# A change to a kernel

A Trainium2 kernel in raw Bass. Each change is traced through the code before it is run; then its result is given, and at the end why.

## The inputs

The reference program's inputs, by name, type and shape:

~~~text
x: float32 [4, 512, 256]
ctx_1024: float32 [4, 512, 256]
itok_BxS2_4_31999: int32 [4, 512]
ctxb_2048x64: float32 [4, 512, 64]
mask_1xS2_bf0: bool [1, 512]
L0_xattn_m_norm_w: float32 [256]
L0_xattn_in_proj_w: float32 [256, 1288]
L0_xattn_conv_w: float32 [768, 4]
L0_xattn_conv_b: float32 [768]
L0_xattn_dt_bias: float32 [8]
L0_xattn_A_log: float32 [8]
L0_xattn_D_skip: float32 [8]
L0_xattn_gnorm_w: float32 [512]
L0_xattn_out_proj_w: float32 [512, 256]
L0_xattn_ca_ln_w: float32 [256]
L0_xattn_ca_ln_b: float32 [256]
L0_xattn_Wq: float32 [256, 256]
L0_xattn_Wk: float32 [256, 256]
L0_xattn_Wv: float32 [256, 256]
L0_xattn_Wo: float32 [256, 256]
L1_xattn_W_q: float32 [256, 128]
L1_xattn_W_k: float32 [256, 128]
L1_xattn_W_v: float32 [256, 128]
L1_xattn_W_o: float32 [128, 256]
L1_xattn_w1: float32 [256, 256]
L1_xattn_b1: float32 [256]
L1_xattn_w2: float32 [256, 256]
L1_xattn_b2: float32 [256]
L2_xattn_q_norm_g: float32 [256]
L2_xattn_q_norm_b: float32 [256]
L2_xattn_kv_norm_g: float32 [256]
L2_xattn_kv_norm_b: float32 [256]
L2_xattn_Wq: float32 [256, 256]
L2_xattn_Wk: float32 [256, 256]
L2_xattn_Wv: float32 [256, 256]
L2_xattn_Wo: float32 [256, 256]
L2_xattn_bo: float32 [256]
L3_xattn_A: float32 [64, 64]
L3_xattn_Bmat: float32 [256, 64]
L3_xattn_Cmat: float32 [64, 256]
L3_xattn_W_in: float32 [256, 256]
L3_xattn_b_in: float32 [256]
L3_xattn_W_qkv: float32 [768, 256]
L3_xattn_b_qkv: float32 [768]
L3_xattn_W_o: float32 [256, 256]
L3_xattn_b_o: float32 [256]
L3_xattn_W_prog: float32 [256, 64]
L3_xattn_b_prog: float32 [256]
L3_xattn_g1: float32 [256]
L3_xattn_beta1: float32 [256]
L3_xattn_g2: float32 [256]
L3_xattn_beta2: float32 [256]
~~~

## The kernel

This version passes the check below. Parts that the changes do not touch are left out, as marked.

~~~python
from contextlib import ExitStack
import numpy as np
import concourse.bass as bass
from concourse import mybir
F32 = mybir.dt.float32
BF16 = mybir.dt.bfloat16
I32 = mybir.dt.int32
ALU = mybir.AluOpType
ACT = mybir.ActivationFunctionType
AX = mybir.AxisListType.X
P = 128
NB = 4
T = 512
D = 256
KD = D // P
NCH = T // P
NT = NB * NCH
EPS = 1e-5
DI = 512
NST = 128
HM = 8
HP = DI // HM
XBC = DI + 2 * NST
XG = XBC // P
CONV = 4
S3 = 64
class Layer:
    def __init__(self, name, heads, dh, kgroup, vcol):
        self.name, self.heads, self.dh = name, heads, dh
        self.width = heads * dh
        self.groups = self.width // P
        self.scale = float(dh) ** -0.5
        self.quads = heads // 4
        self.kgroup, self.vcol = kgroup, vcol
    def key_group(self, q):
        return q if self.dh == 32 else q // 2
    def head(self, q, g):
        return 4 * q + g if self.dh == 32 else 8 * (q // 2) + 2 * g + q % 2
L0 = Layer("L0", 8, 32, 0, 0)
L1 = Layer("L1", 8, 16, 2, 256)
L2 = Layer("L2", 16, 16, 3, 384)
L3 = Layer("L3", 8, 32, 5, 640)
LAYERS = (L0, L1, L2, L3)
KG = sum(l.groups for l in LAYERS)
VW = sum(l.width for l in LAYERS)
STAGES = [(c, li, b) for c in range(NCH) for li in range(4) for b in range(NB)]
NS = len(STAGES)
QUADS = [(G, q) for G, (c, li, b) in enumerate(STAGES) for q in range(LAYERS[li].quads)]
NQ = len(QUADS)
TURN = NQ // NCH
FIRST_QUAD = [min(i for i, (g, _) in enumerate(QUADS) if g == G) for G in range(NS)]
OCTETS = [(G, w) for G, (c, li, b) in enumerate(STAGES) for w in range(LAYERS[li].quads // 2)]
OCTET_AT = {gw: o for o, gw in enumerate(OCTETS)}
def last_quad(G):
    return FIRST_QUAD[G] + LAYERS[STAGES[G][1]].quads - 1
def turn_side(G):
    c, li, b = STAGES[G]
    return c * NB + b + 1
SCAN_FIRST = 15
SCAN_AT = {}
# ... lines 61 to 64 left out
def pack_plan():
    sizes = [
# ... lines 67 to 77 left out
        ("wq3", KD * 256), ("wo3", KD * 256), ("bq3", KD), ("bo3", 256),
        ("win3", KD * 256), ("bin3", KD), ("bmat3", KD * S3), ("g32", KD), ("b32", KD),
        ("at3", S3), ("cmat3", 256),
        ("eyeb", NB),
    ]
# ... lines 83 to 87 left out
PLAN, NPACK = pack_plan()
CUTS = [0, PLAN["tri_le"][0], PLAN["wq0"][0], NPACK]
def after_steps(li):
    step = dict(rd=0, rdT=1, on=2, wo=2, add=3)
    step.update({0: dict(tp=3), 1: dict(f_tp=3, f_xT=4, f_h=4, bias=5, f_relu=5, f_o=5, stats=6, nrm=7, tp=7),
                 2: dict(gelu=4, stats=5, nrm=6, tp=6), 3: dict(bias=2, stats=3, nrm=4, tp=4)}[li])
    tp = step["tp"]
    step.update(xT=tp + 1, q=tp + 1, qT=tp + 2, u_hT=tp + 2, u_u=tp + 2, u_out=tp + 3)
    return step
NEXT = 5
def next_steps(since, tp):
    return dict(stats=since, nrm=since + 1, tp=tp, xT=tp + 1, q=tp + 1, qT=tp + 2)
CHAINS_AT = {}
for _o, (_G, _w) in enumerate(OCTETS):
    CHAINS_AT.setdefault(2 * (FIRST_QUAD[_G] + 2 * _w + 2), []).append(_o)
BEFORE = 12
class Chain:
    def __init__(self, body):
        self.body = body
        self.step = next(body, None)
    def go_on(self, last):
        while self.step is not None and self.step <= last:
            self.step = next(self.body, None)
    def finish(self):
        self.go_on(1000)
def build(nc, x, ctx_in, probs, maskf, pack, kd, vd, out):
    with ExitStack() as stack:
        def sb(name, shape, dt=F32):
            return stack.enter_context(nc.sbuf_tensor(name, shape, dt))
        sems = {}
        def sem(name):
            if name not in sems:
                sems[name] = stack.enter_context(nc.semaphore(name))
            return sems[name]
        W = sb("W", [P, NPACK])
        def w(name, parts=None):
            a, n = PLAN[name]
            v = W[:, a:a + n]
            return v if parts is None else v.rearrange("p (k n) -> p k n", k=parts)
        def col(name, i):
            a, n = PLAN[name]
            return W[:, a + i:a + i + 1]
        def wide(ap, n):
            return ap.unsqueeze(2).to_broadcast([P, ap.shape[1], n])
        RES = sb("RES", [P, NT, D])
        res_by_b = RES[:, :, :].rearrange("p (c b) d -> p c b d", b=NB)
        CX = sb("CX", [P, NT, D])
        XT = CX[:, :, :].rearrange("p a d -> p (a d)").rearrange("p (k b t) -> p k b t", k=KD, b=NB)
        UTraw = sb("UT", [P, (T + 1) * NB])
        SSraw = sb("SS", [P, T * NB])
        R2 = sb("R2", [P, P + 1, NB])
        th3 = sb("th3", [S3, NB])
        UT = UTraw[0:S3, :].rearrange("p (t b) -> p t b", b=NB)
        SS = SSraw[0:S3 + NB, :].rearrange("p (t b) -> p t b", b=NB)
        m_rows = sb("m_rows", [P, T], BF16)
        ones_b = sb("ones_b", [P, P], BF16)
        at2 = sb("at2", [P, P])
        cm = sb("cm", [S3 + NB, D])
        pmT = sb("pmT", [S3, NB])
        negA = sb("negA", [P, HM])
        bq3 = sb("bq3", [P, KD])
# ... lines 149 to 154 left out
            def __init__(self, ap):
                self.ap, self.used = ap, 0
            def take(self, n):
                self.used += n
                assert self.used <= self.ap.shape[1]
                return self.ap[:, self.used - n:self.used]
        a0 = Carve(arena[:, :])
        NX = a0.take(NT * D).rearrange("p (a d) -> p a d", a=NT)
        KS = [a0.take(KG * P).rearrange("p (g n) -> p g n", g=KG) for _ in range(2)]
        VS = [a0.take(VW) for _ in range(2)]
        cT = [[a0.take(KD * P).rearrange("p (k n) -> p k n", k=KD) for _ in range(3)] for _ in range(2)]
        cn = [a0.take(D) for _ in range(2)]
        keep = a0.take(T)
        pb = a0.take(NB * NCH * S3).rearrange("p (b k s) -> p b k s", b=NB, k=NCH)
        early = a0.take(6 * T)[0:1, :]
        m_row = early[:, 0:T]
# ... lines 171 to 176 left out
        NF = 5
# ... lines 178 to 183 left out
            def __init__(self, at, seg, i):
                self.y, self.y2, self.xdt, self.zt, self.xr, self.xw, uT = (at.take(DI) for _ in range(7))
                self.uT = uT.rearrange("p (k n) -> p k n", k=4)
                self.seg = seg.rearrange("p (h n) -> p h n", h=HM)
                self.dec = sb(f"dec{i}", [P, 3, HM])
                self.BG = sb(f"BG{i}", [P, 2, P])
                self.st = sb(f"stm{i}", [P, 4])
# ... lines 191 to 193 left out
        dAm = sb("dAm", [P, HM, P])
        a3 = Carve(arena[:, :])
        kroom = Carve(W[:, PLAN["wk0"][0]:PLAN["kvg2"][0]])
        Ks = [kroom.take(KD * T).rearrange("p (g t) -> p g t", g=KD) for _ in range(4)]
        Vs = [a3.take(NCH * (D + 16)).rearrange("p (k n) -> p k n", k=NCH) for _ in range(4)]
        PT = a3.take(8 * NCH * P).rearrange("p (u k n) -> p u k n", u=8, k=NCH)
        Pr = a3.take(4 * T).rearrange("p (u n) -> p u n", u=4)
        xrow = [a3.take(D) for _ in range(NB)]
        qT = [a3.take(4 * P).rearrange("p (q n) -> p q n", q=4) for _ in range(NB)]
        nrm = [a3.take(D) for _ in range(2)]
        xT = [a3.take(KD * P).rearrange("p (k n) -> p k n", k=KD) for _ in range(2)]
        hT = [a3.take(KD * P).rearrange("p (k n) -> p k n", k=KD) for _ in range(2)]
        orows = [a3.take(D) for _ in range(2)]
        oT = [a3.take(4 * P).rearrange("p (q n) -> p q n", q=4) for _ in range(2)]
        rdw = a3.take(2 * P)
        ov = [a3.take(2 * P) for _ in range(2)]
        ps = stack.enter_context(nc.psum_tensor("ps", [P, 8, 512], F32))
        bank = [[ps[:, 4 * s + i, :] for i in range(4)] for s in range(2)]
        psT = ps[:, 4, :]
        psX = [ps[:, 5, :], ps[:, 6, :]]
        psR = ps[:, 7, :]
        ident = w("ident")
        block = stack.enter_context(nc.Block())
        class Chains:
            def __init__(self, chain_of):
                self.chain_of = chain_of
                self.active = [(Chain(chain_of(None, b)), 5 * (b // 2) - BEFORE) for b in range(NB)]
            def at(self, h):
                for o in CHAINS_AT.get(h, ()):
                    self.active.append((Chain(self.chain_of(o, STAGES[OCTETS[o][0]][2])), h))
                for chain, since in self.active:
                    chain.go_on(h - since)
                self.active = [(chain, since) for chain, since in self.active if chain.step is not None]
        BEFORE_FIRST, AFTER_LAST = range(-BEFORE, 0), range(2 * NQ + 2, 2 * NQ + 14)
        @block.sync
        def _(sp):
# ... lines 230 to 239 left out
            for i in range(3):
                for g in range(4):
                    sp.dma_start(m_rows[32 * g + i:32 * g + i + 1, :], m_part[0:1, i, :]).then_inc(sem("mask_rows"), 16)
            for k in range(NT):
                b, kt = divmod(k, NCH)
# ... lines 245 to 268 left out
        def _(pool):
# ... lines 270 to 272 left out
            pool.memset(Hst[:, :, :], 0.0)
            pool.memset(R2[:, :, :], 0.0)
            pool.memset(at2[:, :], 0.0)
            pool.memset(ones_b[:, :], 1.0).then_inc(sem("zeroed"), 1)
            def root(dst, src, name, n):
                pool.wait_ge(sem(f"{name}_ve"), n)
                nc.gpsimd.tensor_tensor(dst, src, w("neghalf"), ALU.pow).then_inc(sem(f"{name}_rs"), 1)
            pool.wait_ge(sem("par0"), 16)
            for k in range(NT + 2):
                if k < NT:
                    root(st[k % 2][:, 9:10], st[k % 2][:, 8:9], "c", k + 1)
                if k >= NCH and (k - 2) % NCH == NCH - 1:
                    b = (k - 2) // NCH
                    pool.wait_ge(sem("x_ve"), b + 1)
                    nc.gpsimd.tensor_tensor(stx[:, 2, b, :], stx[:, 1, b, :], w("neghalf").to_broadcast([P, NCH]),
                                            ALU.pow).then_inc(sem("x_rs"), 1)
            pool.wait_ge(sem("par_rest"), 32)
# ... lines 290 to 302 left out
            def norm(kind, n, i):
                root(st[i][:, 9:10], st[i][:, 8:9], kind, n)
# ... lines 305 to 324 left out
        def _(act):
            act.wait_ge(sem("par0"), 16)
            act.wait_ge(sem("mod_mm"), 1)
            nc.scalar.copy(pmT[:, :], ps[0:S3, 1, 0:NB]).then_inc(sem("mod_pmT"), 1)
            act.wait_ge(sem("mod_dve"), 7)
            def ctx_ev(k):
                X, s = bank[k % 2], k % 2
                act.wait_ge(sem("c_tpn"), k + 1)
                if k >= 2:
                    act.wait_ge(sem("c_proj"), 4 * (k - 1))
                nc.scalar.copy(cT[s][0].rearrange("p k n -> p (k n)"), X[0][:, 0:D])
                for i, (g, bb) in ((1, ("kvg2", "kvb2")), (2, ("g31", "b31"))):
                    for kk in range(KD):
                        ins = nc.scalar.activation(cT[s][i][:, kk, :], X[0][:, D + kk * P:D + (kk + 1) * P], ACT.Identity,
                                                   bias=col(bb, kk), scale=col(g, kk))
                ins.then_inc(sem("c_ev"), 1)
            def ctx_rows(k):
                X, s = bank[k % 2], k % 2
                act.wait_ge(sem("c_proj"), 4 * k + 2)
                if k >= 2:
                    act.wait_ge(sem(f"c_st{s}"), 32 * (k // 2))
                nc.scalar.copy(KS[s][:, 3:5, :], X[2][:, 0:D].rearrange("p (g n) -> p g n", g=2))
                for g in range(2):
                    nc.scalar.activation(KS[s][:, 5 + g, :], X[2][:, D + g * P:D + (g + 1) * P],
                                         ACT.Identity, bias=col("bk3", g))
                act.wait_ge(sem("c_proj"), 4 * k + 3)
                nc.scalar.copy(VS[s][:, 0:384], X[3][:, 0:384]).then_inc(sem("c_act"), 1)
# ... lines 352 to 367 left out
            def silu(f):
                b, g = divmod(f, XG)
                act.wait_ge(sem("m_fc"), (f + 1) * (CONV - 1))
                nc.scalar.activation(xc[b][:, g, :], acc[f % NF], ACT.Silu).then_inc(sem("m_silu"), 1)
# ... lines 372 to 385 left out
            def masked_dA(k):
                for h in range(HM):
                    ins = nc.scalar.activation(dAm[:, h, :], w("tri_le"), ACT.Identity, scale=dts[:, 11, k, h:h + 1])
                ins.then_inc(sem("m_dAm"), 1)
            act.wait_ge(sem("m_soft"), 19)
            masked_dA(0)
            for k in range(NT + 1):
                r, X = rooms[k % 2], bank[k % 2]
                if k < NT:
                    act.wait_ge(sem("m_rows"), 2 * k + 1)
                    if k >= 2:
                        act.wait_ge(sem("m_Hd"), k - 1)
# ... lines 398 to 403 left out
                    ins.then_inc(sem("m_E"), 1)
                    act.wait_ge(sem("m_rows"), 2 * k + 2)
                    if k >= 2:
                        act.wait_ge(sem("m_state"), k - 1)
# ... lines 408 to 432 left out
            act.wait_ge(sem("m_x1"), NT)
            nc.scalar.copy(SS[S3:, :, :], w("eyeb")[S3:S3 + NB, :].unsqueeze(1).to_broadcast([NB, T, NB])
                           ).then_inc(sem("picks"), 1)
            def evac_xT(name, n, i, g=None, bias=None):
                act.wait_ge(sem(f"{name}_xtp"), n)
                src = psX[i]
                if g is None:
                    nc.scalar.copy(xT[i].rearrange("p k n -> p (k n)"), src[:, 0:D]).then_inc(sem(f"{name}_xT"), 1)
                else:
                    for kk in range(KD):
                        ins = nc.scalar.activation(xT[i][:, kk, :], src[:, kk * P:(kk + 1) * P], ACT.Identity,
                                                   bias=col(bias, kk), scale=col(g, kk))
                    ins.then_inc(sem(f"{name}_xT"), 1)
            def queries(l, n, b, step):
# ... lines 447 to 451 left out
                if l is L3:
                    for gi in range(2):
                        ins = nc.scalar.activation(qT[b][:, gi, :], psX[i][:, D + gi * P:D + (gi + 1) * P], ACT.Identity,
                                                   bias=bq3[:, gi:gi + 1], scale=l.scale)
                else:
                    src = psX[i][:, 0:4 * P] if l is L2 else psX[i][:, D:2 * D]
                    ins = nc.scalar.activation(qT[b][:, 0:l.quads, :].rearrange("p q n -> p (q n)"), src, ACT.Copy,
                                               scale=l.scale)
                ins.then_inc(sem(f"{l.name}_qT"), 1)
            def chain_of(o, b):
# ... lines 462 to 494 left out
                act.wait_ge(sem("u_u"), n)
                nc.scalar.copy(UT[:, c * P + 1:(c + 1) * P + 1, b], psX[i][0:S3, 0:P]).then_inc(sem("u_out"), 1)
                if c + 1 < NCH:
                    yield from queries(L0, n + NB, b, next_steps(NEXT, 7))
            def tanh_step(c, j):
                n = c * P + j
                act.wait_ge(sem("r_z"), n + 1)
                if n:
                    act.wait_ge(sem("r_r"), n)
                nc.scalar.activation(th3[:, :], psR[0:S3, NB * j:NB * (j + 1)], ACT.Tanh,
                                     scale=0.5).then_inc(sem("r_th"), 1)
            def weights_of(Q, a):
                u = 4 * Q + a
                act.wait_ge(sem("u_mx"), 3 * Q + min(a, 2) + 1)
                if Q:
                    act.wait_ge(sem("u_tp"), u - 3)
                nc.scalar.activation(Pr[:, a, :], ps[:, a, :], ACT.Exp, bias=nmax[:, u % 32:u % 32 + 1],
                                     accum_out=den[:, u % 32:u % 32 + 1]).then_inc(sem("u_exp"), 1)
            def keep_turned(Q, a):
                act.wait_ge(sem("u_tp"), 4 * Q + a + 1)
                if Q >= 2:
                    act.wait_ge(sem("u_pv"), Q - 1)
                nc.scalar.copy(PT[:, (4 * Q + a) % 8, :, :].rearrange("p k n -> p (k n)"), psT
                               ).then_inc(sem("u_ev_act"), 1)
            def keep_values(Q):
                G, q = QUADS[Q]
                o = OCTET_AT[G, q // 2]
                act.wait_ge(sem("u_pv"), Q + 1)
                if o >= 2:
                    act.wait_ge(sem("on"), o - 1)
                nc.scalar.copy(ov[o % 2][:, q % 2 * P:(q % 2 + 1) * P], psT[:, 0:P]).then_inc(sem("u_cv"), 1)
            def scan(i):
                if i in SCAN_AT:
                    tanh_step(*SCAN_AT[i])
# ... lines 529 to 555 left out
            for j in range(P):
                act.wait_ge(sem("e_z"), j + 1)
                nc.scalar.activation(R2[0:S3, j + 1, :], psR[0:S3, NB * j:NB * (j + 1)], ACT.Silu).then_inc(sem("e_r"), 1)
        @block.vector
        def _(dve):
# ... lines 561 to 574 left out
            dve.wait_ge(sem("mod_mm"), 2)
            nc.vector.tensor_tensor(cm[S3:, :], ps[S3:S3 + NB, 0, 0:D], w("bprog3")[S3:S3 + NB, :], ALU.add).then_inc(sem("mod_dve"), 1)
            own = dict(stats=0, sums=0)
            def norm_stats(kind, n, i, src):
                own["stats"] += 2
                nc.vector.bn_stats(st[i][:, 0:6], src).then_inc(sem("norm_stats"), 1)
                dve.wait_ge(sem("norm_stats"), own["stats"] - 1)
                nc.vector.bn_aggr(st[i][:, 6:8], st[i][:, 0:6]).then_inc(sem("norm_stats"), 1)
                dve.wait_ge(sem("norm_stats"), own["stats"])
                nc.vector.tensor_scalar(st[i][:, 8:9], st[i][:, 7:8], EPS, None, ALU.add).then_inc(sem(f"{kind}_ve"), 1)
            def norm_rows(kind, n, i, src, dst):
                dve.wait_ge(sem(f"{kind}_rs"), n)
                nc.vector.tensor_scalar(dst, src, st[i][:, 6:7], st[i][:, 9:10], ALU.subtract,
                                        ALU.mult).then_inc(sem(f"{kind}_nrm"), 1)
            def ctx_norm(k):
                if k % NCH == 0:
                    dve.wait_ge(sem(f"cin{k // NCH}"), 16)
                norm_stats("c", k + 1, k % 2, CX[:, k, :])
                if k >= 2:
                    dve.wait_ge(sem("c_tpn"), k - 1)
                norm_rows("c", k + 1, k % 2, CX[:, k, :], cn[k % 2])
            def ctx_keys(k):
                X, s, kt = bank[k % 2], k % 2, k % NCH
                dve.wait_ge(sem("c_proj"), 4 * k + 1)
                if k >= 2:
                    dve.wait_ge(sem(f"c_st{s}"), 32 * (k // 2))
                nc.vector.tensor_tensor(KS[s][:, 0:2, :], X[1][:, 0:256].rearrange("p (g n) -> p g n", g=2),
                                        keep[:, kt * P:(kt + 1) * P].unsqueeze(1).to_broadcast([P, 2, P]), ALU.mult)
                nc.vector.tensor_copy(KS[s][:, 2, :], X[1][:, 256:384]).then_inc(sem("c_keys"), 1)
            def ctx_values(k):
                X, s = bank[k % 2], k % 2
                dve.wait_ge(sem("c_proj"), 4 * k + 4)
                nc.vector.tensor_copy(VS[s][:, 384:640], X[0][:, 0:256])
                dve.wait_ge(sem("c_act"), k + 1)
                nc.vector.tensor_tensor(VS[s][:, 640:896], X[0][:, 256:512], w("bv3"), ALU.add).then_inc(sem("c_dve"), 1)
            def x_square(k):
                b, c = divmod(k, NCH)
                if c == 0:
                    dve.wait_ge(sem(f"xin{b}"), 16)
                nc.vector.tensor_tensor_reduce(out=NX[:, c * NB + b, :], in0=RES[:, c * NB + b, :], in1=RES[:, c * NB + b, :],
                                               scale=1.0, scalar=0.0, op0=ALU.mult, op1=ALU.add,
                                               accum_out=stx[:, 0, b, c:c + 1]).then_inc(sem("x_ss"), 1)
                if c == NCH - 1:
                    dve.wait_ge(sem("x_ss"), k + 1)
                    nc.vector.tensor_scalar(stx[:, 1, b, :], stx[:, 0, b, :], 1.0 / D, EPS, ALU.mult,
                                            ALU.add).then_inc(sem("x_ve"), 1)
            def x_rows(k):
                b, c = divmod(k, NCH)
                dve.wait_ge(sem("x_rs"), b + 1)
                nc.vector.tensor_scalar(NX[:, c * NB + b, :], RES[:, c * NB + b, :], stx[:, 2, b, c:c + 1], None,
                                        ALU.mult).then_inc(sem("x_nrm"), 1)
            def weights():
                dve.wait_ge(sem("par_rest"), 32)
                dve.wait_ge(sem("zeroed"), 1)
                for k in range(4):
                    nc.vector.tensor_scalar(w("outw", 4)[:, k, :], w("outw", 4)[:, k, :], col("gnorm", k), None, ALU.mult)
                for kk in range(KD):
                    nc.vector.tensor_scalar(w("inw", KD)[:, kk, :], w("inw", KD)[:, kk, :], col("mnorm", kk), None, ALU.mult)
                nc.vector.tensor_scalar(at2[0:S3, 0:S3], W[0:S3, PLAN["at3"][0]:PLAN["at3"][0] + S3], 0.5, None, ALU.mult)
                nc.vector.tensor_scalar(bq3[:, :], w("bq3"), L3.scale, None, ALU.mult)
                nc.vector.tensor_copy(cm[0:S3, :], W[0:S3, PLAN["cmat3"][0]:PLAN["cmat3"][0] + D]).then_inc(sem("weights"), 1)
            ctx_norm(0)
            ctx_norm(1)
# ... lines 638 to 656 left out
            def softplus():
# ... lines 658 to 660 left out
                nc.vector.tensor_tensor(d(0), ps[:, 0, 0:NT * HM].rearrange("p (a h) -> p a h", a=NT),
                                        w("dtb").unsqueeze(1).to_broadcast([P, NT, HM]), ALU.add).then_inc(sem("m_soft"), 1)
                dve.wait_ge(sem("m_soft"), 1)
                nc.vector.tensor_scalar(d(1), d(0), 0.0, None, ALU.max).then_inc(sem("m_soft"), 1)
# ... lines 665 to 683 left out
                dve.wait_ge(sem("m_soft"), 18)
                nc.vector.tensor_tensor(d(11), d(10), negA[:, :].unsqueeze(1).to_broadcast([P, NT, HM]),
                                        ALU.mult).then_inc(sem("m_soft"), 1)
            for f in range(NB * XG):
# ... lines 688 to 698 left out
            for k in range(NT + 1):
# ... lines 700 to 704 left out
                if k < NT:
                    dve.wait_ge(sem("m_xr"), k + 1)
                    nc.vector.tensor_tensor(r.BG[:, 1, :], X[0][:, P:2 * P], w("tri_le"), ALU.mult).then_inc(sem("m_GT"), 1)
                    dve.wait_ge(sem("m_GT"), k + 1)
                    nc.vector.tensor_tensor(r.seg, r.seg, r.BG[:, 1, :].unsqueeze(1).to_broadcast([P, HM, P]),
                                            ALU.mult).then_inc(sem("m_M"), 1)
                    if k >= 2:
# ... lines 712 to 741 left out
            def queries(kind, n, i, src, step, freed=None):
                yield step["stats"]
                norm_stats(kind, n, i, src)
                yield step["nrm"]
                if freed:
                    dve.wait_ge(sem(freed[0]), freed[1])
                norm_rows(kind, n, i, src, nrm[i])
            def add(dst, src, other, name, n):
                nc.vector.tensor_tensor(dst, src, other, ALU.add).then_inc(sem(name), 1)
                dve.wait_ge(sem(name), n)
            def add_more(dst, src, other):
                own["sums"] += 1
                add(dst, src, other, "row_sum", own["sums"])
            def chain_of(o, b):
                if o is None:
                    yield from queries("pre", b + 1, b % 2, RES[:, b, :], next_steps(0, 1), ("L0_xtp", b - 1) if b >= 2 else None)
                    return
                G, wq = OCTETS[o]
# ... lines 760 to 798 left out
                if li == 3:
                    add_more(res, res, X[:, D:2 * D])
                    yield from queries("u", n, i, res, step, ("u_xtp", n - 2) if b >= 2 else None)
                    if c + 1 < NCH:
                        yield from queries("pre", n + NB, i, RES[:, (c + 1) * NB + b, :], next_steps(NEXT, 7), ("u_xtp", n))
            def silu_step(c, j):
                n = c * P + j
                dve.wait_ge(sem("r_th"), n + 1)
                nc.vector.scalar_tensor_tensor(R2[0:S3, j + 1, :], th3[:, :], 1.0, psR[0:S3, NB * j:NB * (j + 1)],
                                               ALU.add, ALU.mult).then_inc(sem("r_r"), 1)
                if j == P - 1:
                    dve.wait_ge(sem("r_r"), n + 1)
                    if c == 0:
                        dve.wait_ge(sem("picks"), 1)
                    nc.vector.scalar_tensor_tensor(SS[0:S3, c * P:(c + 1) * P, :], R2[0:S3, 1:, :], 0.5,
                                                   UT[:, c * P + 1:(c + 1) * P + 1, :], ALU.mult, ALU.add
                                                   ).then_inc(sem("r_ss"), 1)
                    dve.wait_ge(sem("r_ss"), c + 1)
                    nc.vector.tensor_copy(R2[0:S3, 0, :], R2[0:S3, P, :]).then_inc(sem("r_last"), 1)
            def maxima(Q, a):
                u = 4 * Q + 2 * a
                dve.wait_ge(sem("u_s"), Q + 1)
                if a == 0:
                    for g in range(2):
                        nc.vector.tensor_reduce(nmax[:, (u + g) % 32:(u + g) % 32 + 1], ps[:, g, :], AX, ALU.max,
                                                negate=True).then_inc(sem("u_mx"), 1)
                    return
                nc.vector.tensor_reduce(nmax[:, u % 32:u % 32 + 2], ps[:, 2:4, :], AX, ALU.max,
                                        negate=True).then_inc(sem("u_mx"), 1)
            def keep_turned(Q, a):
                dve.wait_ge(sem("u_tp"), 4 * Q + a + 1)
                if Q >= 2:
                    dve.wait_ge(sem("u_pv"), Q - 1)
                nc.vector.tensor_copy(PT[:, (4 * Q + a) % 8, :, :].rearrange("p k n -> p (k n)"),
                                      ps[:, a, :]).then_inc(sem("u_ev_dve"), 1)
            def scan(i):
                if i in SCAN_AT:
                    silu_step(*SCAN_AT[i])
# ... lines 837 to 857 left out
            dve.wait_ge(sem("r_last"), NCH - 1)
            nc.vector.tensor_scalar(R2[0:S3, 0, :], R2[0:S3, 0, :], 0.5, None, ALU.mult).then_inc(sem("e_half"), 1)
            for i in range((NCH - 1) * NB):
                dve.wait_ge(sem("o_mm"), i + 1)
                nc.vector.tensor_tensor(RES[:, i, :], RES[:, i, :], ps[:, i % 4, 0:D], ALU.add).then_inc(sem("o_row"), 1)
            dve.wait_ge(sem("e_r"), P)
            nc.vector.tensor_tensor(SS[0:S3, T - P:, :], R2[0:S3, 1:, :], UT[:, T - P + 1:, :], ALU.add).then_inc(sem("e_half"), 1)
            for b in range(NB):
                dve.wait_ge(sem("o_mm"), (NCH - 1) * NB + b + 1)
# ... lines 867 to 869 left out
        def _(pe):
            mm = nc.tensor.matmul
            pe.wait_ge(sem("par0"), 16)
            pe.wait_ge(sem("early_in"), 48)
            for b in range(NB):
                for k in range(NCH):
                    ins = mm(ps[0:S3, 1, b:b + 1], pb[:, b, k, :], w("inv512"), start=k == 0, stop=k == NCH - 1)
            ins.then_inc(sem("mod_mm"), 1)
            pe.wait_ge(sem("mod_pmT"), 1)
            a = PLAN["wprog3"][0]
            mm(ps[S3:S3 + NB, 0, 0:D], pmT[:, :], W[0:S3, a:a + D], start=True, stop=True).then_inc(sem("mod_mm"), 1)
            def turn(dst, src, n):
                for k in range(n):
                    ins = nc.tensor.transpose(dst[:, k * P:(k + 1) * P], src[:, k * P:(k + 1) * P], ident)
                return ins
            def proj_T(dst, wname, src, n):
                for g in range(n):
                    for kk in range(KD):
                        ins = mm(dst[:, g * P:(g + 1) * P], w(wname, KD)[:, kk, g * P:(g + 1) * P], src[:, kk, :],
                                 start=kk == 0, stop=kk == KD - 1)
                return ins
            def proj(dst, wname, src, n, parts=KD, at_col=0):
                for kk in range(parts):
                    ins = mm(dst, src[:, kk, :], w(wname, parts)[:, kk, at_col:at_col + n], start=kk == 0, stop=kk == parts - 1)
                return ins
            def ctx_turn(k):
                X = bank[k % 2]
                if k >= 2:
                    pe.wait_ge(sem("c_dve"), k - 1)
                if k % NCH == 0:
                    pe.wait_ge(sem(f"cin{k // NCH}"), 16)
                turn(X[0], CX[:, k, :], KD)
                pe.wait_ge(sem("c_nrm"), k + 1)
                turn(X[0][:, D:2 * D], cn[k % 2], KD).then_inc(sem("c_tpn"), 1)
# ... lines 904 to 928 left out
            for b in range(NB):
                pe.wait_ge(sem("x_nrm"), NCH * (b + 1))
                for cp in range(2):
                    X = ps[:, 2 * b + cp, :].rearrange("p (k c n) -> p k c n", k=KD, c=2)
# ... lines 933 to 939 left out
            def time_steps():
                for k in range(NT):
                    c, b = divmod(k, NB)
                    for kk in range(KD):
                        ins = mm(ps[:, 0, k * HM:(k + 1) * HM], XT[:, kk, b, c * P:(c + 1) * P], inw[:, kk, DI + XBC:], start=kk == 0,
                                 stop=kk == KD - 1)
                ins.then_inc(sem("m_dt0"), 1)
            for f in range(NB * XG):
                b, g = divmod(f, XG)
                X = ps[:, (f + 1) % 8, :]
# ... lines 950 to 955 left out
                for kk in range(KD):
                    ins = mm(X, inw[:, kk, DI + g * P:DI + (g + 1) * P], XT[:, kk, b, :], start=kk == 0, stop=kk == KD - 1)
                ins.then_inc(sem("m_in"), 1)
            pe.wait_ge(sem("m_fa"), NB * XG)
            for k in range(NT + 1):
# ... lines 961 to 964 left out
                if k < NT:
                    pe.wait_ge(sem("m_dAm"), k + 1)
                    if k >= 2:
                        pe.wait_ge(sem("m_uT"), k - 1)
                        pe.wait_ge(sem("m_x1"), k - 1)
                        pe.wait_ge(sem("m_H"), k - 1)
                    for i in range(2):
                        mm(X[1 + i], w("tri_gt"), dAm[:, 4 * i:4 * i + 4, :].rearrange("p h n -> p (h n)"),
                           start=True, stop=True)
                    for q, name in enumerate(("tri_le", "tri_gt", "ones")):
                        ins = mm(X[0][:, 256 + q * HM:256 + (q + 1) * HM], w(name), dts[:, 11, k, :], start=True, stop=True)
                    ins.then_inc(sem("m_rows"), 1)
                    if k == 0:
                        pe.wait_ge(sem("m_silu"), NB * XG)
                    for g in range(4):
                        nc.tensor.transpose(X[3][:, g * P:(g + 1) * P], xs[:, g, part], ident)
                    pe.wait_ge(sem("m_dec"), k + 1)
                    nc.tensor.transpose(X[0][:, 0:P], xs[:, 4, part], ident)
                    mm(X[0][:, P:2 * P], xs[:, 4, part], xs[:, 5, part], start=True, stop=True).then_inc(sem("m_rows"), 1)
                if k:
                    pe.wait_ge(sem("m_un"), k)
                    turn(bank[(k - 1) % 2][1], rooms[(k - 1) % 2].y, 4).then_inc(sem("m_utp"), 1)
                if k < NT:
                    pe.wait_ge(sem("m_E"), k + 1)
                    if c:
                        pe.wait_ge(sem("m_H"), k - NB + 1)
                    mm(X[1], xs[:, 5, part], Hst[:, b, :], start=True, stop=True).then_inc(sem("m_z"), 1)
                    pe.wait_ge(sem("m_xr"), k + 1)
                    for kk in range(KD):
                        ins = mm(X[3], XT[:, kk, b, part], inw[:, kk, 0:DI], start=kk == 0, stop=kk == KD - 1)
                    ins.then_inc(sem("m_z"), 1)
                if k:
                    pe.wait_ge(sem("m_uT"), k)
                    proj(bank[(k - 1) % 2][0][:, 0:D], "outw", rooms[(k - 1) % 2].uT, D, 4).then_inc(sem("m_out"), 1)
                if k < NT:
                    pe.wait_ge(sem("m_M"), k + 1)
                    pe.wait_ge(sem("m_xdt"), k + 1)
                    for h in range(HM):
                        ins = mm(X[2][:, h * HP:(h + 1) * HP], r.seg[:, h, :], r.xdt[:, h * HP:(h + 1) * HP], start=True,
                                 stop=True)
                    ins.then_inc(sem("m_intra"), 1)
                    pe.wait_ge(sem("m_xw"), k + 1)
                    pe.wait_ge(sem("m_zs"), k + 1)
                    mm(X[3], r.BG[:, 0, :], r.xw, start=True, stop=True).then_inc(sem("m_state"), 1)
            pe.wait_ge(sem("m_x1"), NT)
            def queries(kind, l, n, b, step, freed=None):
                i = b % 2
                yield step["tp"]
                if freed:
                    pe.wait_ge(sem(freed[0]), freed[1])
                if kind:
                    pe.wait_ge(sem(f"{kind}_nrm"), n)
                    turn(psX[i], nrm[i], KD).then_inc(sem(f"{l.name}_xtp"), 1)
                else:
                    pe.wait_ge(sem("x2"), n)
                    turn(psX[i], xrow[b], KD).then_inc(sem(f"{l.name}_xtp"), 1)
                yield step["q"]
                pe.wait_ge(sem(f"{l.name}_xT"), n)
                dst = psX[i] if l is L2 else psX[i][:, D:]
                proj_T(dst, f"wq{LAYERS.index(l)}", xT[i], l.quads).then_inc(sem(f"{l.name}_q"), 1)
            def chain_of(o, b):
                if o is None:
                    yield from queries("pre", L0, b + 1, b, next_steps(0, 1), ("L0_qT", b - 1) if b >= 2 else None)
                    return
                G, wq = OCTETS[o]
                c, li, _ = STAGES[G]
                l, i, n, step = LAYERS[li], b % 2, turn_side(G), after_steps(li)
                X = psX[i]
                yield step["rdT"]
                pe.wait_ge(sem("rdw"), o + 1)
                if wq:
                    pe.wait_ge(sem("on"), o)
                elif G < 2:
                    pe.wait_ge(sem("L0_qT"), NB)
                else:
                    p, pli, _ = STAGES[G - 2]
                    if pli < 3:
                        pe.wait_ge(sem(f"{LAYERS[pli + 1].name}_qT"), turn_side(G - 2))
                    elif p + 1 < NCH:
                        pe.wait_ge(sem("L0_qT"), turn_side(G - 2) + NB)
                    else:
                        pe.wait_ge(sem("u_out"), turn_side(G - 2))
                turn(X[:, D:], rdw, 2).then_inc(sem("rdT"), 1)
                if l.quads != 2 * (wq + 1):
                    return
                yield step["wo"]
                pe.wait_ge(sem("on"), o + 1)
                proj(X[:, D:2 * D], f"wo{li}", oT[i], D, 4 if l is L2 else 2).then_inc(sem(f"{l.name}_op"), 1)
                if li == 1:
                    yield step["f_tp"]
                    pe.wait_ge(sem("x3"), n)
                    turn(X, xrow[b], KD).then_inc(sem("f_xtp"), 1)
                    yield step["f_h"]
                    pe.wait_ge(sem("f_xT"), n)
                    proj_T(X[:, D:], "w1", xT[i], KD).then_inc(sem("f_h"), 1)
                    yield step["f_o"]
                    pe.wait_ge(sem("f_hT"), n)
                    proj(X[:, 0:D], "w2", hT[i], D).then_inc(sem("f_o"), 1)
                if li < 3:
                    yield from queries((None, "L2", "L3")[li], LAYERS[li + 1], n, b, step)
                    return
                yield step["tp"]
                pe.wait_ge(sem("u_nrm"), n)
                turn(X, nrm[i], KD).then_inc(sem("u_xtp"), 1)
                yield step["q"]
                pe.wait_ge(sem("u_xT"), n)
                proj_T(X[:, D:], "win3", xT[i], KD).then_inc(sem("u_h"), 1)
                yield step["u_u"]
                pe.wait_ge(sem("u_hT"), n)
                for kk in range(KD):
                    ins = mm(X[0:S3, 0:P], w("bmat3", KD)[:, kk, :], hT[i][:, kk, :], start=kk == 0, stop=kk == KD - 1)
                ins.then_inc(sem("u_u"), 1)
                if c + 1 < NCH:
                    yield from queries("pre", L0, n + NB, b, next_steps(NEXT, 7), ("u_out", n))
            def preload(c):
                a3 = PLAN["at3"][0]
                pe.wait_ge(sem("zeroed"), 4)
                pe.wait_ge(sem("u_out"), NB * (c + 1))
                mm(psR, W[0:S3, a3:a3 + P], UT[:, c * P:(c + 1) * P, :].rearrange("p t b -> p (t b)"),
                   start=True, stop=True, skip_group_check=True)
            def state_step(c, j):
                n = c * P + j
                if j == 0:
                    if c:
                        pe.wait_ge(sem("r_last"), c)
                    preload(c)
                else:
                    pe.wait_ge(sem("r_r"), n)
                mm(psR[:, NB * j:NB * (j + 1)], at2[:, :], R2[:, j, :], start=False, stop=True,
                   skip_group_check=True).then_inc(sem("r_z"), 1)
            def scores(Q):
                G, q = QUADS[Q]
                c, li, b = STAGES[G]
                l = LAYERS[li]
                if q == 0:
                    pe.wait_ge(sem(f"k_in{G % 4}"), 16 * (G // 4 + 1))
                    pe.wait_ge(sem(f"{l.name}_qT"), turn_side(G))
                if Q:
                    pe.wait_ge(sem("u_exp"), 4 * Q)
                    pe.wait_ge(sem("u_ev_dve"), 2 * Q)
                for g in range(4):
                    rows = slice(32 * g, 32 * g + 32)
                    ins = mm(ps[:, g, :], qT[b][rows, q, :], Ks[G % 4][rows, l.key_group(q), :], start=True, stop=l is not L0)
                if l is L0:
                    for g in range(4):
                        rows = slice(32 * g, 32 * g + 3)
                        ins = mm(ps[:, g, :], ones_b[rows, :], m_rows[rows, :], start=False, stop=True)
                ins.then_inc(sem("u_s"), 1)
            def turn_weights(Q, a):
                pe.wait_ge(sem("u_exp"), 4 * Q + a + 1)
                if a == 2 and Q:
                    pe.wait_ge(sem("u_cv"), Q)
                if a == 3:
                    pe.wait_ge(sem("u_ev_act"), 2 * Q + 1)
                turn((ps[:, 0, :], ps[:, 1, :], psT, psT)[a], Pr[:, a, :], NCH).then_inc(sem("u_tp"), 1)
            def values(Q):
                G, q = QUADS[Q]
                c, li, b = STAGES[G]
                l = LAYERS[li]
                pe.wait_ge(sem("u_ev_act"), 2 * Q + 2)
                pe.wait_ge(sem("u_ev_dve"), 2 * Q + 2)
                if q == 0:
                    pe.wait_ge(sem(f"v_in{G % 4}"), 16 * (G // 4 + 1))
                for kt in range(NCH):
                    for g in range(4):
                        first = l.head(q, g) * l.dh
                        ins = mm(psT[32 * g:32 * g + 32, 0:P], Vs[G % 4][:, kt, first:first + 32],
                                 PT[:, (4 * Q + g) % 8, kt, :], start=kt == 0, stop=kt == NCH - 1)
                ins.then_inc(sem("u_pv"), 1)
            def scan(i):
                if i in SCAN_AT:
                    state_step(*SCAN_AT[i])
            chains = Chains(chain_of)
            for h in BEFORE_FIRST:
                chains.at(h)
            for Q in range(NQ + 1):
                if Q < NQ:
                    scores(Q)
                if Q:
                    turn_weights(Q - 1, 3)
                scan(4 * Q)
                chains.at(2 * Q)
                if Q:
                    values(Q - 1)
                scan(4 * Q + 1)
                if Q < NQ:
                    turn_weights(Q, 0)
                scan(4 * Q + 2)
                if Q < NQ:
                    turn_weights(Q, 1)
                chains.at(2 * Q + 1)
                if Q < NQ:
                    turn_weights(Q, 2)
                scan(4 * Q + 3)
            for h in AFTER_LAST:
                chains.at(h)
            pe.wait_ge(sem("e_half"), 1)
            preload(NCH - 1)
            a3 = PLAN["at3"][0]
            for j in range(P):
                if j:
                    pe.wait_ge(sem("e_r"), j)
                mm(psR[:, NB * j:NB * (j + 1)], W[0:S3, a3:a3 + P], R2[0:S3, j, :], start=False, stop=True,
                   skip_group_check=True).then_inc(sem("e_z"), 1)
                i, odd = divmod(j, 10)
                if odd == 3 and i < (NCH - 1) * NB:
                    if i >= 4:
                        pe.wait_ge(sem("o_row"), i - 3)
                    c, b = divmod(i, NB)
                    mm(ps[:, i % 4, 0:D], SS[:, c * P:(c + 1) * P, b], cm[:, :], start=True, stop=True).then_inc(sem("o_mm"), 1)
            pe.wait_ge(sem("o_row"), (NCH - 1) * NB)
            pe.wait_ge(sem("e_half"), 2)
            for b in range(NB):
                mm(ps[:, b, 0:D], SS[:, T - P:, b], cm[:, :], start=True, stop=True).then_inc(sem("o_mm"), 1)
def kernel(**inputs):
    import concourse.bacc as bacc
    from concourse.bass_utils import run_bass_kernel_spmd
    def a(name):
        return np.asarray(inputs[name])
    def parts(m):
        k = m.shape[0] // P
        return m.reshape(k, P, -1).transpose(1, 0, 2).reshape(P, -1)
    def chan(v):
        return v.reshape(-1, P).T
    def rows(v):
        return np.broadcast_to(v.reshape(1, -1), (P, v.size))
    def half(m):
        out = np.zeros((P, m.shape[1]), np.float32)
        out[:m.shape[0]] = m
        return out
    def spaced(m):
        out = np.zeros((m.shape[0] // 16, 32, m.shape[1]), np.float32)
        out[:, :16] = m.reshape(-1, 4, 2, 16, m.shape[1]).transpose(0, 2, 1, 3, 4).reshape(-1, 16, m.shape[1])
        return out.reshape(-1, m.shape[1])
    def split(m):
        out = np.zeros((D, m.shape[1] // P, 2, 4, 2, 16), np.float32)
        for e in range(2):
            out[:, :, e, :, e] = m.reshape(D, -1, 4, 2, 16)[:, :, :, e]
        return out.reshape(D, -1)
    i = np.arange(P)
    wqkv, bqkv = a("L3_xattn_W_qkv"), a("L3_xattn_b_qkv")
    vals = {
        "ident": np.eye(P, dtype=np.float32),
        "wk0": parts(a("L0_xattn_Wk")), "wv0": parts(a("L0_xattn_Wv")),
        "wk1": parts(a("L1_xattn_W_k")), "wv1": parts(a("L1_xattn_W_v")),
        "wk2": parts(a("L2_xattn_Wk")), "wv2": parts(a("L2_xattn_Wv")),
        "wk3": parts(wqkv[D:2 * D].T), "wv3": parts(wqkv[2 * D:].T),
        "kvg2": chan(a("L2_xattn_kv_norm_g")), "kvb2": chan(a("L2_xattn_kv_norm_b")),
        "g31": chan(a("L3_xattn_g1")), "b31": chan(a("L3_xattn_beta1")),
        "bk3": chan(bqkv[D:2 * D]), "bv3": rows(bqkv[2 * D:]),
        "tri_le": (i[:, None] <= i[None, :]).astype(np.float32),
        "tri_gt": (i[:, None] > i[None, :]).astype(np.float32),
        "ones": np.ones((P, P), np.float32),
        "inw": parts(a("L0_xattn_in_proj_w")), "mnorm": chan(a("L0_xattn_m_norm_w")),
        "gnorm": chan(a("L0_xattn_gnorm_w")),
        "convw": parts(a("L0_xattn_conv_w")), "convb": chan(a("L0_xattn_conv_b")),
        "dtb": rows(a("L0_xattn_dt_bias")), "alog": rows(a("L0_xattn_A_log")), "dskip": rows(a("L0_xattn_D_skip")),
        "outw": parts(a("L0_xattn_out_proj_w")),
        "wq0": parts(a("L0_xattn_Wq")), "wo0": parts(a("L0_xattn_Wo")),
        "lng0": chan(a("L0_xattn_ca_ln_w")), "lnb0": chan(a("L0_xattn_ca_ln_b")),
        "wq1": parts(split(a("L1_xattn_W_q"))), "wo1": parts(spaced(a("L1_xattn_W_o"))),
        "w1": parts(a("L1_xattn_w1").T), "w2": parts(a("L1_xattn_w2").T),
        "b1": chan(a("L1_xattn_b1")), "b2": rows(a("L1_xattn_b2")),
        "wq2": parts(split(a("L2_xattn_Wq"))), "wo2": parts(spaced(a("L2_xattn_Wo"))),
        "qg2": chan(a("L2_xattn_q_norm_g")), "qb2": chan(a("L2_xattn_q_norm_b")), "bo2": rows(a("L2_xattn_bo")),
        "wq3": parts(wqkv[:D].T), "wo3": parts(a("L3_xattn_W_o").T), "bq3": chan(bqkv[:D]),
        "bo3": rows(a("L3_xattn_b_o")),
        "win3": parts(a("L3_xattn_W_in").T), "bin3": chan(a("L3_xattn_b_in")), "bmat3": parts(a("L3_xattn_Bmat")),
        "g32": chan(a("L3_xattn_g2")), "b32": chan(a("L3_xattn_beta2")),
        "at3": half(a("L3_xattn_A").T), "cmat3": half(a("L3_xattn_Cmat")), "wprog3": half(a("L3_xattn_W_prog").T),
        "bprog3": rows(a("L3_xattn_b_prog")),
        "neghalf": np.full((P, 1), -0.5, np.float32),
        "inv512": np.full((P, 1), 1.0 / T, np.float32),
        "eyeb": (i[:, None] == S3 + np.arange(NB)[None, :]).astype(np.float32),
    }
    pack = np.zeros((P, NPACK), np.float32)
    for name, (first, n) in PLAN.items():
        pack[:, first:first + n] = vals[name]
    mask = np.zeros((T, 4), np.uint8)
    mask[:, 0] = a("mask_1xS2_bf0").reshape(-1).view(np.uint8)
    nc = bacc.Bacc("TRN2", target_bir_lowering=False, num_devices=1)
    arrays, aps = {}, []
    for name, arr in (("x", a("x")), ("ctx", a("ctx_1024")), ("probs", a("ctxb_2048x64")),
                      ("mask", mask.view(np.int32).reshape(-1)), ("pack", pack)):
        arr = np.ascontiguousarray(arr)
        arrays[f"in_{name}"] = arr
        aps.append(nc.dram_tensor(f"in_{name}", arr.shape, mybir.dt.from_np(arr.dtype), kind="ExternalInput").ap())
    kd = nc.dram_tensor("keys", (NB, P, KG, T), F32, kind="Internal").ap()
    vd = nc.dram_tensor("values", (NB, P, NCH, VW), F32, kind="Internal").ap()
    out = nc.dram_tensor("out_0", (NB, T, D), F32, kind="ExternalOutput").ap()
    build(nc, *aps, kd, vd, out)
    r = run_bass_kernel_spmd(nc, [arrays], core_ids=[0])
    return r.results[0]["out_0"]
~~~

## The check

Each version is built for the chip and then run in the instruction-level simulator with its race detector on. The run must end, and the outputs must be finite and agree with the reference within bounds. A version can fail by a data race, a semaphore race, a deadlock, NaN or inf, wrong values, a read of memory that it has not written, or a refusal by the build. The simulator fills memory that was never written with NaN and refuses most reads of bytes that still belong to an earlier tile. The race detector takes semaphore waits and drains, with what follows from them, as order. Queue order serves between TensorE's matmuls and transposes, except in the row-tile case below; on another engine it does not order a compute instruction's write after an earlier compute instruction's read, whatever the distance. It also counts as data races, when nothing orders them, two engines on one PSUM bank and 32-partition quadrant, reads included; two matmuls from different row tiles of one tiling mode into one bank and quadrant; and two Pool instructions in which different Q7 cores both read or both write the same 16 partitions, the cores being counted from each operand's start partition. A wait on an engine's compute instruction covers its earlier compute instructions. Most reads of SBUF or PSUM bytes last written under another tensor's name are refused, padding included.

## Change 1, to the kernel above

~~~diff
--- before.py
+++ after.py
@@ -1164,7 +1164,7 @@
             for j in range(P):
                 if j:
                     pe.wait_ge(sem("e_r"), j)
-                mm(psR[:, NB * j:NB * (j + 1)], W[0:S3, a3:a3 + P], R2[0:S3, j, :], start=False, stop=True,
+                mm(psR[0:S3, NB * j:NB * (j + 1)], W[0:S3, a3:a3 + S3], R2[0:S3, j, :], start=False, stop=True,
                    skip_group_check=True).then_inc(sem("e_z"), 1)
                 i, odd = divmod(j, 10)
                 if odd == 3 and i < (NCH - 1) * NB:
@@ -1172,6 +1172,8 @@
                         pe.wait_ge(sem("o_row"), i - 3)
                     c, b = divmod(i, NB)
                     mm(ps[:, i % 4, 0:D], SS[:, c * P:(c + 1) * P, b], cm[:, :], start=True, stop=True).then_inc(sem("o_mm"), 1)
+                else:
+                    mm(psT.rearrange("p (a n) -> p a n", a=4), ones_b[:, :], ones_b[:, :].unsqueeze(1).to_broadcast([P, 4, P]), start=True, stop=True)
             pe.wait_ge(sem("o_row"), (NCH - 1) * NB)
             pe.wait_ge(sem("e_half"), 2)
             for b in range(NB):
~~~

### Trace

1. Hunk one, in the last-turn loop (`for j in range(P)`): output goes from `psR[:, 4j:4j+4]` to `psR[0:S3, ...]` (bank 7, quadrants 0 and 1), and the stationary operand from `W[0:S3, a3:a3 + P]` to `W[0:S3, a3:a3 + S3]`. Hunk two adds an `else` to `if odd == 3 and i < (NCH - 1) * NB`: a bf16 matmul of `ones_b` by a broadcast `ones_b` into `psT` (bank 4, all 512 columns). It touches no semaphore.

2. Narrower step: shapes. lhsT is [64, 64], rhs `R2[0:S3, j, :]` is [64, 4], output [64, 4]: K=64, M=64, N=4. Operands start at partition 0, as does the output. `at3` is S3 = 64 columns wide, so the slice now stays inside it; the old one ran into `cmat3`.

3. Does the accumulation still work? `preload(NCH - 1)` issues `start=True` over 128 partitions × 512 columns of bank 7, so every column's bit is set in all four quadrants. At j=0, j=64 and j=127 the step adds into columns 0:4, 256:260 and 508:512 with `start=False`. Its add lands on the preloaded partitions 0-63. Partitions 64-127 just keep the preload's sums.

4. Is anything dropped that is read later? The reader is `nc.scalar.activation(R2[0:S3, j + 1, :], psR[0:S3, ...], ACT.Silu)`, partitions 0-63 only. The upper 64 rows came from `cmat3` columns and went nowhere.

5. Bank 7 between engines: step j waits `e_r >= j`, met when ACT's reading of step j-1 has completed; ACT waits `e_z >= j + 1`, still attached to the real step. For j=1: PE waits e_r 1, ACT waited e_z 1. For j=127: e_r 127, e_z 128. The preload and steps all use K=64 from row 0, so no two row tiles meet there, and TensorE order serves.

6. Which branch runs? j=3 gives i=0, j=13 i=1, up to j=113 i=11: twelve real `o_mm` matmuls. j=123 gives i=12, which fails `i < 12` and takes the `else`. So 116 fillers; `o_mm` still reaches 12 and then 16. The `o_row` waits do not move.

7. Who could still be using bank 4 when the first filler (j=0) starts? ACT reads `psT` in `keep_turned` and in `keep_values`, the last being `keep_values(NQ - 1)` after `values(NQ - 1)`. The filler itself waits for nothing. Ahead of it, `preload` has `pe.wait_ge(sem("u_out"), NB * (c + 1))`, 16 with c=3. `u_out` is incremented by ACT once per b and c in L3's chain, 4×4 = 16, so 16 needs the very last. The last octet's chain begins at h = 2·NQ and its u_out step is 8, hence in `AFTER_LAST`, behind `keep_values(NQ - 1)` on ACT. That wait covers ACT's earlier reads.

8. And DVE? Its `keep_turned` reads `ps[:, a, :]`, banks 0 and 1 by the PE's destinations. Parts of its chain_of are left out, but `pe.wait_ge(sem("e_half"), 1)` covers everything DVE issued before `e_half`, the quad loop included.

9. Accesses alongside the fillers: ACT reads bank 7, DVE reads `ps[:, i % 4, 0:D]`, banks 0-3. The final matmuls use banks 0-3 too. Bank 4 is disjoint from them, and no later printed line reads it. Filler after filler into it is TensorE order, all with K=128 and one full row tile. Earlier `values` groups ended with `stop`.

10. `ones_b` contents: `pool.memset(ones_b[:, :], 1.0).then_inc(sem("zeroed"), 1)` fills all 128×128 under its own tensor name. `preload` waits `zeroed` 4; some of those increments are in lines left out, but `scores` already relies on these bytes. PE only reads it, behind that wait, so no hazard arises. Each sum is 128, finite.

11. Legality: both operands are bf16 and the output is fp32 PSUM, as in the mask matmuls of `scores`. Output [128, 4, 128] is 512 fp32 = 2 KiB, exactly one bank; the moving operand has N=512 with a step-0 middle dim and unit inner step. Partition comes from dim 0 on each side. The Trainium skill's TensorE page caps the moving operand at 128×512, which this meets. It gives no separate rule on a repeated element in a moving pattern, and a step of 0 is an ordinary step/count pair.

12. Weighing: the numbers on partitions 0-63 are unchanged, and the fillers, apparently there to keep the array busy, write a bank whose readers have finished. The riskiest new access is the j=0 filler against ACT's last `psT` read, closed by the `u_out` wait of 16. Remaining doubt is the builder's view of the broadcast operand. The forecast is a pass.

Verdict before the run: it passes the check (chance of passing: 90 in 100).

### Result

The version passed the check. It also gave the right result on a Trainium2 chip.

## Why change 1 passed

A near version read memory that it had not written, or went out of bounds:

~~~text
RuntimeError: Attempt to read data for sbuf tensor m_rows (id: 13) accessed memory that's partially uninitialized
~~~

From that version to this one:

~~~diff
--- before.py
+++ after.py
@@ -1174,5 +1174,5 @@
                     mm(ps[:, i % 4, 0:D], SS[:, c * P:(c + 1) * P, b], cm[:, :], start=True, stop=True).then_inc(sem("o_mm"), 1)
                 else:
-                    mm(psT, ones_b[:, :], m_rows[:, :], start=True, stop=True)
+                    mm(psT.rearrange("p (a n) -> p a n", a=4), ones_b[:, :], ones_b[:, :].unsqueeze(1).to_broadcast([P, 4, P]), start=True, stop=True)
             pe.wait_ge(sem("o_row"), (NCH - 1) * NB)
             pe.wait_ge(sem("e_half"), 2)
~~~

The added matmul could most easily break on what it reads. It takes all 128 partitions of its operands, and the printed code writes `m_rows` only through `m_rows[32 * g + i:32 * g + i + 1, :]` for i 0 to 2 and g 0 to 3, which is 12 of its 128 rows. The near version streamed `m_rows[:, :]` in the filler, and its message names `m_rows` as partially uninitialized. The one differing line replaces that operand with `ones_b`, filled over 128×128 by `pool.memset(ones_b[:, :], 1.0)`. `preload` waits on `zeroed` before any filler. In `scores` the mask matmul was safe because it slices `m_rows[rows, :]` to three rows per group. The rule, that the bytes a plain matmul reads must be written before they are read, comes from the check and the message.

The other risk is bank 4. `psT` was read by ACT, and PE waits for `u_out` 16 in `preload(NCH - 1)` before the first filler. After that, in the printed lines, ACT reads bank 7 and DVE banks 0 to 3. The narrowed step loses nothing, since ACT reads only `psR[0:S3, ...]`. The chip run also gave the right result.

The trace in hindsight. Step 10 decided it, by finding that the memset fills all of `ones_b`. Two details are false. Step 7 says "its u_out step is 8": for L3 `tp` is 4 and `u_out` is `tp + 3`, so 7, at h = 2·NQ + 7, still in `AFTER_LAST`. Step 10 says "`scores` already relies on these bytes": `scores` reads only 12 rows of `ones_b`, and the filler reads 128; the memset of the whole tensor closes it.

Step 7's "behind `keep_values(NQ - 1)` on ACT" rests on the left-out ACT loop. Step 10's count of 4 for `zeroed` also rests partly on left-out increments. The pass settles the doubt about the broadcast operand.

To carry over. When a dummy matmul is added to a kernel, check that every partition of its operands has been written, not just the rows that an existing matmul slices. Check too that the bank it writes has no reader left.
